# A change to a kernel

A Trainium2 kernel in raw Bass. Each change is traced through the code before it is run; then its result is given, and at the end why.

## The inputs

From the reference program:

~~~python
kernel_name = 'mk_vit_tower_d1_tok_img512_r4_0fbce1'
~~~

The reference program's inputs, by name, type and shape:

~~~text
x: float32 [16, 128, 60, 108]
L0_tok_W: float32 [128, 6272]
L0_tok_b: float32 [128]
L0_attn_qkv_w: float32 [384, 128]
L0_attn_qkv_b: float32 [384]
L0_attn_out_w: float32 [128, 128]
L0_attn_out_b: float32 [128]
L0_ffn_ln1_g: float32 [128]
L0_ffn_ln1_b: float32 [128]
L0_ffn_Wq: float32 [128, 128]
L0_ffn_bq: float32 [128]
L0_ffn_Wk: float32 [128, 128]
L0_ffn_bk: float32 [128]
L0_ffn_Wv: float32 [128, 128]
L0_ffn_bv: float32 [128]
L0_ffn_Wo: float32 [128, 128]
L0_ffn_bo: float32 [128]
L0_ffn_gate_W: float32 [128, 8]
L0_ffn_gate_b: float32 [8]
L0_ffn_W1: float32 [8, 128, 512]
L0_ffn_b1: float32 [8, 512]
L0_ffn_W2: float32 [8, 512, 128]
L0_ffn_b2: float32 [8, 128]
~~~

## The kernel

This version passes the check below. Parts that the changes do not touch are left out, as marked.

~~~python
from contextlib import ExitStack
import numpy as np
import concourse.bass as bass
from concourse import mybir
F32 = mybir.dt.float32
F32R = mybir.dt.float32r
BF16 = mybir.dt.bfloat16
U16 = mybir.dt.uint16
ALU = mybir.AluOpType
ACT = mybir.ActivationFunctionType
AX = mybir.AxisListType
B, C, HI, WI = 16, 128, 60, 108
KH, STRIDE, PAD = 7, 3, 3
HO, WO = (HI + 2 * PAD - KH) // STRIDE + 1, (WI + 2 * PAD - KH) // STRIDE + 1
TAPS = KH * KH
L = HO * WO
HL = L // 2
H, HD = 8, C // 8
KB = 120
NB = L // KB
GH = 4
NG = H // GH
ATT = 2
STEPS = 2 * NB
GROWS = GH * NB
TILES = 2 * GROWS
ONES_FROM = (0, 2, 6)
ONES = 2 * len(ONES_FROM)
AHEAD = 8
PER_STEP = 5
ROWS1_STEP = 10
PAIRS = ATT * NG * STEPS * 2
NP = 4
OUTS = ATT * NG * 2
E, FF = 8, 4 * C
FB = FF // C
EPS = 1e-5
SCALE = 1.0 / float(HD) ** 0.5
HROWS = HO // 2
XROWS = 37
XCOLS = (WI + 2 * PAD) // STRIDE
ROW0 = (0, 27)
BASE = (0, PAD)
CHUNKS = (((0, 11), (11, 10), (21, 10)), ((27, 11), (38, 11), (49, 11)))
CH = 3
CPI = 2 * CH
RAW_ROWS = 11
BIG_TAPS = 40
TERMS = ((0, 0), (0, 1), (1, 0), (1, 1), (0, 2), (2, 0))
SROWS = HD * len(TERMS)
MAXROW = C - 3
STACK_IN = 16 * len(TERMS)
def slot_uses():
    u = []
    for a in range(ATT):
        u += ["mean1", "var1", "q1", "k1", "v1"] if a == 1 else []
        u += [f"max{a}.{n}" for n in range(GROWS)] + [f"rows{a}0"]
        for g in range(NG):
            for s in range(STEPS):
                u += [f"s{a}{g}.{s}.{pair}" for pair in range(2)]
                if (g, s) == (0, ROWS1_STEP):
                    u += [f"rows{a}1"]
        u += [f"out{a}"]
    u += ["mean2", "var2"]
    for e in range(E):
        for f in range(FB):
            u += [f"h{e}.{f}"]
            if (e, f) == (0, 1):
                u += ["onehot", "weight"]
            if f == 2 and e + 1 < E:
                u += [f"mask{e + 1}"]
    return u + ["gw", "b2"]
T_INDEX = {name: n for n, name in enumerate(slot_uses())}
assert len(T_INDEX) % 2 == 0
T_PER = len(T_INDEX) // 2
def slot(use):
    return T_INDEX[use] % 2
def filled(i, use):
    return i * T_PER + (T_INDEX[use] // 2 + 1)
def before(i, use):
    return i * T_PER + T_INDEX[use] // 2
def pair_no(a, g, s, pair):
    return ((a * NG + g) * STEPS + s) * 2 + pair
LOADS = {
    "mean_w": [C, C], "ident": [C, C], "cos": [C, L], "sin": [C, L], "key": [KB, NB, E], "ones8": [E, C],
    "vecs": [C, 12], "b1": [C, E * FB], "q0": [C, C], "qp0": [C, C], "k0": [C, C], "kp0": [C, C], "v0": [C, C],
    "q1": [C, C], "k1": [C, C], "v1": [C, C], "bv0": [KB, C], "bv1": [KB, C],
    "o0": [C, NG, C], "o1": [C, NG, C], "gate_w": [C, E], "gate_b": [KB, NB, E],
    "w1": [C, E * FF], "w2": [C, E * FB, C], "b2": [E, C],
}
VEC = {n: k for k, n in enumerate(
    ["conv_b", "q0", "qp0", "k0", "kp0", "q1", "k1", "o0", "o1", "ln_g", "ln_b", "eps"])}
FILL = ({"split": 9, "tiles": 24, "rows0": 7, "rows1": TAPS},
        {"mean": 3, "var": 4, "split": 14, "tiles": 13, "rows0": 7, "rows1": TAPS})
PIECES = [(name, hf) for z in "qk" for hf in range(2) for name in (f"{z}0", f"{z}p0")] + [("v0", 0), ("v0", 1)]
EARLY = 2
HIGH_AT, MIDDLE_AT = 11, 15
def build(nc, x, w_conv, sel_rows, consts, out):
    with ExitStack() as ctx:
        def sb(name, shape, dt=F32):
            return ctx.enter_context(nc.sbuf_tensor(name, shape, dt))
        def psum(name, shape):
            return ctx.enter_context(nc.psum_tensor(name, shape, F32))
        def sem(name):
            return ctx.enter_context(nc.semaphore(name))
        T = [psum(f"T{s}", [128, 2, 512]) for s in range(2)]
        M = psum("M", [128, 2, 512])
        O = psum("O", [128, 512])
        CV = psum("CV", [128, 512])
        def halves(ap):
            return ap.rearrange("p (a b) -> p a b", a=2)
        def tv(use):
            return T[slot(use)][:, :, 0:HL]
        wch, wcl = sb("wch", [C, TAPS, C], F32R), sb("wcl", [C, TAPS, C], F32R)
        K = {name: sb(name, shape) for name, shape in LOADS.items()}
        selb = sb("selb", [E, E, C], BF16)
        def vec(name):
            return K["vecs"][:, VEC[name]:VEC[name] + 1]
        raw = [sb(f"raw{n}", [C, RAW_ROWS, WI]) for n in range(2)]
        xh = sb("xh", [C, XROWS, STRIDE, XCOLS], F32R)
        xl = sb("xl", [C, XROWS, STRIDE, XCOLS], F32R)
        hc, h1, nx = sb("hc", [C, L]), sb("h1", [C, L]), sb("nx", [C, L])
        xc, sq = sb("xc", [C, L]), sb("sq", [C, L])
        qk = sb("qk", [C, 2, L])
        parts = sb("parts", [C, 6, L], BF16)
        V = sb("V", [KB, NB, H, 32])
        rm2, rm = sb("rm2", [KB, GROWS, 2]), sb("rm", [KB, NG * GROWS])
        rmt, rmp = sb("rmt", [GROWS, KB]), sb("rmp", [GROWS, 3, KB], BF16)
        gt, gs = sb("gt", [KB, 6, NB, E]), sb("gs", [KB, 4, NB])
        onehotT, weightT = sb("onehotT", [E, L], BF16), sb("weightT", [E, L])
        P = [parts[:, 2 * n:2 * n + 2, :].rearrange("p a b -> p (a b)").bitcast(F32)[0:KB, :].rearrange(
            "p (j q) -> p j q", j=2) for n in range(3)] + [sq[0:KB, :].rearrange("p (j q) -> p j q", j=2)]
        xc0, sq0, nx0 = (parts[:, 2 * n:2 * n + 2, :].rearrange("p a b -> p (a b)").bitcast(F32) for n in range(3))
        big = sb("big", [128, H * 2 * L], BF16)
        stack = big[:, :].rearrange("p (s h n) -> p s h n", h=H, s=2)
        bigf = big[:, :].bitcast(F32)
        tok = bigf[:, 0:L]
# ... lines 138 to 140 left out
        o_sb, sums = xc[:, 0:HL], xc[:, HL:L]
        on = [qk[:, g, :] for g in range(NG)]
        conv_w_loaded, consts_loaded = sem("conv_w_loaded"), sem("consts_loaded")
        weights_split, cleared = sem("weights_split"), sem("cleared")
        t_full, t_read = [sem(f"t_full{s}") for s in range(2)], [sem(f"t_read{s}") for s in range(2)]
        m_full, m_read = [sem(f"m_full{s}") for s in range(2)], [sem(f"m_read{s}") for s in range(2)]
        o_read = sem("o_read")
        conv_full, conv_read = sem("conv_full"), sem("conv_read")
        raw_in = [sem(f"raw_in{n}") for n in range(2)]
        x_high, x_split = sem("x_high"), sem("x_split")
        sq_ready, log_ready, rstd_ready, n_ready = sem("sq_ready"), sem("log_ready"), sem("rstd_ready"), sem("n_ready")
        stats_full, stats_read = sem("stats_full"), sem("stats_read")
        sq0_ready, rstd0_ready, n0_ready = sem("sq0_ready"), sem("rstd0_ready"), sem("n0_ready")
        piece_full, piece_read = sem("piece_full"), sem("piece_read")
        rope_ready = sem("rope_ready")
        high_ready, rest_ready, mid_ready, low_ready = (sem(f"{n}_ready") for n in ("high", "rest", "mid", "low"))
        ones_ready = sem("ones_ready")
        stacked = [sem(f"stacked{h}") for h in range(H)]
        rowmax_ready, rowmax_part, rowmax_in = sem("rowmax_ready"), sem("rowmax_part"), sem("rowmax_in")
        pv_done = sem("pv_done")
        sums_ready, inverse_ready, on_ready = sem("sums_ready"), sem("inverse_ready"), sem("on_ready")
        tok_ready = sem("tok_ready")
        gate_full, gate_read = sem("gate_full"), sem("gate_read")
        gate_step, gate_exp = sem("gate_step"), sem("gate_exp")
        down_done, acc_read = sem("down_done"), sem("acc_read")
        y_ready, stored = sem("y_ready"), sem("stored")
        held = {nc.vector.engine: sem("held_vector"), nc.gpsimd.engine: sem("held_gpsimd")}
        ALL_CONSTS = 16 * (len(LOADS) + 1)
        def hold(eng):
            eng.sem_inc(held[eng.engine], 1)
        def first(m):
            return isinstance(m, int) and m == 0
        def every_image(eng, body):
            body(0, True, True)
            with eng.Fori(1, B - 2) as i:
                body(i, True, True)
            body(B - 2, True, False)
            body(B - 1, False, False)
        block = ctx.enter_context(nc.Block())
        @block.sync
        def _(sp):
            def load_rows(m, half, chunks=range(CH)):
                for c in chunks:
                    row0, rows = CHUNKS[half][c]
                    n, b = CH * half + c, (CH * half + c) % 2
                    if not (isinstance(m, int) and CPI * m + n < 2):
                        sp.wait_ge(x_split, m * CPI + (n - 1))
                    sp.dma_start(raw[b][:, 0:rows, :], x[m, :, row0:row0 + rows, :]).then_inc(raw_in[b], 16)
            load_rows(0, 0)
            sp.dma_start(bigf[:, 0:BIG_TAPS * C].rearrange("p (t n) -> p t n", n=C),
                         w_conv[:, 0:BIG_TAPS, :]).then_inc(conv_w_loaded, 16)
            sp.dma_start(qk[:, :, :].rearrange("p a b -> p (a b)")[:, 0:(TAPS - BIG_TAPS) * C].rearrange(
                "p (t n) -> p t n", n=C), w_conv[:, BIG_TAPS:TAPS, :]).then_inc(conv_w_loaded, 16)
            for name in LOADS:
                sp.dma_start(K[name][:], consts[name]).then_inc(consts_loaded, 16)
            sp.dma_start(parts[:, :, :].rearrange("p a b -> p (a b)").bitcast(F32)[0:E, 0:E * C],
                         sel_rows).then_inc(consts_loaded, 16)
            load_rows(0, 1)
            load_rows(1, 0)
            def stack_heads(i, a):
                sp.wait_ge(low_ready, i * 2 * ATT + (2 * a + 2))
                for h in range(H):
                    if a == 0 and h == H - 2:
                        sp.wait_ge(stored, i * 16)
                    for r, (qp, kp) in enumerate(TERMS):
                        sp.dma_start(stack[HD * r:HD * (r + 1), :, h, :],
                                     parts[HD * h:HD * (h + 1), qp:4 + kp:3 + kp - qp, :]).then_inc(stacked[h], 16)
            def body(i, next_conv, load_ahead):
                if next_conv:
                    load_rows(i + 1, 1, range(CH - 1))
                sp.wait_ge(y_ready, i)
                stack_heads(i, 0)
                if next_conv:
                    load_rows(i + 1, 1, [CH - 1])
                if load_ahead:
                    load_rows(i + 2, 0, range(CH - 1))
                stack_heads(i, 1)
                if load_ahead:
                    load_rows(i + 2, 0, [CH - 1])
                sp.wait_ge(y_ready, i + 1)
                sp.dma_start(out[i], sel).then_inc(stored, 16)
            every_image(sp, body)
            sp.wait_ge(stored, B * 16)
        @block.tensor
        def _(pe):
            def mm(out_ap, lhsT, rhs, start=True, stop=True, **kw):
                return nc.tensor.matmul(out_ap, lhsT, rhs, start=start, stop=stop, skip_group_check=True, **kw)
            def project(i, use, w, src):
                pe.wait_ge(t_read[slot(use)], before(i, use))
                for hf in range(2):
                    last = mm(T[slot(use)][0:w.shape[-1], hf, 0:HL], w, src[:, hf * HL:(hf + 1) * HL])
                last.then_inc(t_full[slot(use)], 1)
            def conv_tap(m, half, tap):
                if tap == 0:
                    pe.wait_ge(x_split, m * CPI + CH * (half + 1))
                    pe.wait_ge(conv_read, m * 2 + half)
                kh, kw = divmod(tap, KH)
                r0 = BASE[half] + kh
                def window(t):
                    return t[:, r0:r0 + STRIDE * (HROWS - 1) + 1:STRIDE, kw % STRIDE, kw // STRIDE:kw // STRIDE + WO]
                acc = CV[:, 0:HL].rearrange("p (r w) -> p r w", w=WO)
                mm(acc, wch[:, tap, :], window(xh), start=(tap == 0), stop=False)
                mm(acc, wcl[:, tap, :], window(xh), start=False, stop=False)
                last = mm(acc, wch[:, tap, :], window(xl), start=False, stop=(tap == TAPS - 1))
                if tap == TAPS - 1:
                    last.then_inc(conv_full, 1)
            taps = []
            def fill(l, place, n=None):
                floor = TAPS if l == 0 else 0
                for _ in range(max(0, min(FILL[l][place] if n is None else n, len(taps) - floor))):
                    conv_tap(*taps.pop(0))
            def layernorm(i, l, src):
                project(i, f"mean{l}", K["mean_w"][:], src)
                if l == 1:
                    fill(l, "mean")
                pe.wait_ge(sq_ready, i * 2 + l)
                project(i, f"var{l}", K["mean_w"][:], sq[:])
                if l == 1:
                    fill(l, "var")
            def values(i):
                use = "v1"
                pe.wait_ge(t_read[slot(use)], before(i, use))
                for b in range(NB):
                    last = mm(T[slot(use)][0:KB, b // 3, (b % 3) * C:(b % 3 + 1) * C],
                              nx[:, b * KB:(b + 1) * KB], K["v1"][:])
                last.then_inc(t_full[slot(use)], 1)
            def first_mean(m):
                pe.wait_ge(conv_read, m * 2 + 2)
                for hf in range(2):
                    if not first(m):
                        pe.wait_ge(m_read[hf], m * ATT * TILES // 2)
                    last = mm(M[:, hf, 0:HL], K["mean_w"][:], hc[:, hf * HL:(hf + 1) * HL])
                last.then_inc(stats_full, 1)
            def first_variance(m):
                pe.wait_ge(sq0_ready, m + 1)
                for hf in range(2):
                    last = mm(M[:, hf, 0:HL], K["mean_w"][:], sq0[:, hf * HL:(hf + 1) * HL])
                last.then_inc(stats_full, 1)
            def piece(m, n):
                name, hf = PIECES[n]
                if n == 0:
                    pe.wait_ge(n0_ready, m + 1)
                    if not first(m):
                        pe.wait_ge(o_read, m * OUTS)
                pe.wait_ge(piece_read, m * len(PIECES) + n)
                if name == "v0":
                    for b in range(3):
                        t = (3 * hf + b) * KB
                        last = mm(O[0:KB, b * C:(b + 1) * C], nx0[:, t:t + KB], K["v0"][:])
                else:
                    last = mm(O[:, 0:HL], K[name][:], nx0[:, hf * HL:(hf + 1) * HL])
                last.then_inc(piece_full, 1)
            def scores_of(i, a, h, qb, hf, dst):
                return mm(dst[0:KB, hf, 0:HL], stack[0:MAXROW, 0, h, qb * KB:(qb + 1) * KB],
                          stack[0:MAXROW, 1, h, hf * HL:(hf + 1) * HL])
            def head_stacked(i, a, h):
                if a == 0 and h in ONES_FROM:
                    pe.wait_ge(ones_ready, i * ONES + 2 * (ONES_FROM.index(h) + 1))
                pe.wait_ge(stacked[h], i * ATT * STACK_IN + (a + 1) * STACK_IN)
            def max_pair(i, a, n):
                h, qb = divmod(n, NB)
                if qb == 0:
                    head_stacked(i, a, h)
                use = f"max{a}.{n}"
                pe.wait_ge(t_read[slot(use)], before(i, use))
                for hf in range(2):
                    last = scores_of(i, a, h, qb, hf, T[slot(use)])
                last.then_inc(t_full[slot(use)], 1)
            def max_tile(i, a, n):
                h, qb, hf = GH + n // (2 * NB), n // 2 % NB, n % 2
                if n % (2 * NB) == 0:
                    head_stacked(i, a, h)
                if a == 0 and n < 2:
                    pe.wait_ge(acc_read, i * E)
                    pe.wait_ge(stats_read, (i + 1) * 2)
                pe.wait_ge(m_read[hf], (i * ATT + a) * TILES // 2 + n // 2)
                scores_of(i, a, h, qb, hf, M).then_inc(m_full[hf], 1)
            def max_rows(i, a, g):
                use = f"rows{a}{g}"
                pe.wait_ge(t_read[slot(use)], before(i, use))
                if g == 0:
                    for n in range(GROWS - 2, GROWS):
                        pe.wait_ge(t_read[slot(f"max{a}.{n}")], filled(i, f"max{a}.{n}"))
                else:
                    pe.wait_ge(rowmax_ready, i * ATT + (a + 1))
                nc.tensor.transpose(T[slot(use)][0:GROWS, 0, 0:KB], rm[:, g * GROWS:(g + 1) * GROWS],
                                    K["ident"][0:KB, 0:KB]).then_inc(t_full[slot(use)], 1)
            def scores(i, a, g, s, pair):
                qh, kb = divmod(s, NB)
                if s == 0 and pair == 0:
                    pe.wait_ge(rowmax_in, i * ATT * NG * 48 + (a * NG + g + 1) * 48)
                use = f"s{a}{g}.{s}.{pair}"
                pe.wait_ge(t_read[slot(use)], before(i, use))
                for j in range(2):
                    h = GH * g + 2 * pair + j
                    last = mm(T[slot(use)][0:KB, j, 0:HL], stack[:, 1, h, kb * KB:(kb + 1) * KB],
                              stack[:, 0, h, qh * HL:(qh + 1) * HL])
                last.then_inc(t_full[slot(use)], 1)
            def weighted(i, a, g, s, n0=0, n1=HL):
                qh, kb = divmod(s, NB)
                if kb == 0:
                    pe.wait_ge(o_read, i * OUTS + ((a * NG + g) * 2 + qh))
                    if (a, g, qh) == (0, 0, 0):
                        pe.wait_ge(piece_read, (i + 1) * len(PIECES))
                for pair in range(2):
                    use = f"s{a}{g}.{s}.{pair}"
                    pe.wait_ge(t_read[slot(use)], filled(i, use))
                for j in range(GH):
                    last = mm(O[32 * j:32 * (j + 1), n0:n1], V[:, kb, GH * g + j, :],
                              P[pair_no(a, g, s, j // 2) % NP][:, j % 2, n0:n1], start=(kb == 0), stop=(kb == NB - 1),
                              tile_position=(0, 32 * j))
                    if j % 2 and n1 == HL:
                        last.then_inc(pv_done, 1)
            def attention(i, a, next_conv):
                fill(a, "split")
                for n in range(GROWS):
                    max_pair(i, a, n)
                    t = FILL[a]["tiles"]
                    fill(a, "tiles", (n + 1) * t // GROWS - n * t // GROWS)
                for n in range(2):
                    max_tile(i, a, n)
                max_rows(i, a, 0)
                for n in range(2, AHEAD):
                    fill(a, "rows0", 1)
                    max_tile(i, a, n)
                fill(a, "rows0", FILL[a]["rows0"] - (AHEAD - 2))
                n = AHEAD
                for s in range(STEPS):
                    for part in range(PER_STEP):
                        if part < 2:
                            scores(i, a, 0, s, part)
                        elif part == 2 and (s - 1) % NB == 0:
                            weighted(i, a, 0, s - 1)
                        elif part < 4 and s and (s - 1) % NB:
                            weighted(i, a, 0, s - 1, *((0, HL // 2), (HL // 2, HL))[part - 2])
                        if n < TILES:
                            max_tile(i, a, n)
                            n += 1
                    if s == ROWS1_STEP:
                        max_rows(i, a, 1)
                weighted(i, a, 0, STEPS - 1)
                fill(a, "rows1")
                for s in range(STEPS):
                    for pair in range(2):
                        scores(i, a, 1, s, pair)
                    if s:
                        weighted(i, a, 1, s - 1)
                weighted(i, a, 1, STEPS - 1)
                if a == 1 and next_conv:
                    first_mean(i + 1)
                use = f"out{a}"
                pe.wait_ge(t_read[slot(use)], before(i, use))
                pe.wait_ge(on_ready, i * OUTS + (a + 1) * NG * 2)
                for hf in range(2):
                    for g in range(NG):
                        last = mm(T[slot(use)][:, hf, 0:HL], K[f"o{a}"][:, g, :], on[g][:, hf * HL:(hf + 1) * HL],
                                  start=(g == 0), stop=(g == NG - 1))
                last.then_inc(t_full[slot(use)], 1)
            def down(i, n):
                e, f = divmod(n, FB)
                if f == 0:
                    pe.wait_ge(acc_read, i * E + e)
                    if e == 0:
                        pe.wait_ge(gate_read, i + 1)
                use = f"h{e}.{f}"
                pe.wait_ge(t_read[slot(use)], filled(i, use))
                for hf in range(2):
                    last = mm(M[:, hf, 0:HL], K["w2"][:, n, :], hid[n % 3][:, hf * HL:(hf + 1) * HL],
                              start=(f == 0), stop=(f == FB - 1))
                last.then_inc(down_done, 1)
            def gate_rows(i, use, src, step):
                pe.wait_ge(t_read[slot(use)], before(i, use))
                pe.wait_ge(gate_step, i * 8 + step)
                for b in range(NB):
                    last = nc.tensor.transpose(T[slot(use)][0:E, b // 3, (b % 3) * KB:(b % 3 + 1) * KB], src[:, b, :],
                                               K["ident"][0:KB, 0:KB])
                last.then_inc(t_full[slot(use)], 1)
            def experts(i, next_conv):
# ... lines 419 to 421 left out
                for hf in range(2):
                    pe.wait_ge(m_read[hf], (i + 1) * ATT * TILES // 2)
                for b in range(NB):
                    last = mm(M[0:KB, 0, b * E:(b + 1) * E], tok[:, b * KB:(b + 1) * KB], K["gate_w"][:])
                last.then_inc(gate_full, 1)
                for n in range(E * FB):
                    e, f = divmod(n, FB)
                    project(i, f"h{e}.{f}", K["w1"][:, n * C:(n + 1) * C], tok)
                    if n:
                        down(i, n - 1)
                    if next_conv and n + EARLY < len(PIECES):
                        piece(i + 1, n + EARLY)
                    if n == 1:
                        gate_rows(i, "onehot", gt[:, 4], 5)
                        gate_rows(i, "weight", gt[:, 5], 8)
                    if f == 2 and e + 1 < E:
                        use = f"mask{e + 1}"
                        pe.wait_ge(t_read[slot(use)], before(i, use))
# ... lines 440 to 447 left out
            def body(i, next_conv, load_ahead):
                taps[:] = [(i + 1, half, tap) for half in range(2) for tap in range(TAPS)] if next_conv else []
                attention(i, 0, next_conv)
                pe.wait_ge(t_read[slot("out0")], filled(i, "out0"))
                layernorm(i, 1, h1)
                pe.wait_ge(n_ready, i * 2 + 1)
                for use in ("q1", "k1"):
                    project(i, use, K[use][:], nx)
                values(i)
                attention(i, 1, next_conv)
                if next_conv:
                    first_variance(i + 1)
                pe.wait_ge(t_read[slot("out1")], filled(i, "out1"))
                layernorm(i, 2, xc)
                if next_conv:
                    for n in range(EARLY):
                        piece(i + 1, n)
                experts(i, next_conv)
            pe.wait_ge(weights_split, 3)
# ... lines 467 to 472 left out
            for n in range(len(PIECES)):
                piece(0, n)
            every_image(pe, body)
        @block.scalar
        def _(act):
            def evac_conv(m, half):
                act.wait_ge(conv_full, m * 2 + (half + 1))
                nc.scalar.activation(hc[:, half * HL:(half + 1) * HL], CV[:, 0:HL], ACT.Identity,
                                     bias=vec("conv_b")).then_inc(conv_read, 1)
            def layernorm(i, l):
                act.wait_ge(t_read[slot(f"mean{l}")], filled(i, f"mean{l}"))
                nc.scalar.activation(sq[:], xc[:], ACT.Square).then_inc(sq_ready, 1)
                use = f"var{l}"
                act.wait_ge(t_full[slot(use)], filled(i, use))
                nc.scalar.activation(halves(sq[:]), tv(use), ACT.Ln, bias=vec("eps")).then_inc(t_read[slot(use)], 1)
                act.wait_ge(t_read[slot(use)], filled(i, use))
                nc.scalar.activation(sq[:], sq[:], ACT.Exp, scale=-0.5).then_inc(rstd_ready, 1)
            def first_layernorm(m):
                act.wait_ge(stats_read, m * 2 + 1)
                nc.scalar.activation(sq0, xc0, ACT.Square).then_inc(sq0_ready, 1)
                act.wait_ge(stats_full, m * 2 + 2)
                nc.scalar.activation(halves(sq0), M[:, :, 0:HL], ACT.Ln, bias=vec("eps")).then_inc(stats_read, 1)
                act.wait_ge(stats_read, m * 2 + 2)
                nc.scalar.activation(sq0, sq0, ACT.Exp, scale=-0.5).then_inc(rstd0_ready, 1)
            def high(i, a):
                if a == 0:
                    act.wait_ge(rope_ready, i * 2 + 2)
                    act.wait_ge(piece_full, (i + 1) * len(PIECES))
                for z, name in enumerate(("q", "k")):
                    if a == 1:
                        use = f"{name}1"
                        act.wait_ge(t_full[slot(use)], filled(i, use))
                        nc.scalar.activation(halves(qk[:, z, :]), tv(use), ACT.Identity,
                                             bias=vec(use)).then_inc(t_read[slot(use)], 1)
                        act.wait_ge(t_read[slot(use)], filled(i, use))
                    nc.scalar.activation(parts[:, 3 * z, :], qk[:, z, :], ACT.Copy).then_inc(high_ready, 1)
            def middle(i, a):
                for z in range(2):
                    act.wait_ge(rest_ready, i * 2 * ATT + (2 * a + z + 1))
                    nc.scalar.activation(parts[:, 3 * z + 1, :], qk[:, z, :], ACT.Copy).then_inc(mid_ready, 1)
            def rows(i, a, g):
                use = f"rows{a}{g}"
                act.wait_ge(t_full[slot(use)], filled(i, use))
                nc.scalar.activation(rmt[:], T[slot(use)][0:GROWS, 0, 0:KB], ACT.Copy,
                                     scale=-1.0).then_inc(t_read[slot(use)], 1)
            def rows_in(i, a, g):
                act.wait_ge(ones_ready, (i + 1) * ONES)
                act.wait_ge(rowmax_part, i * 20 + (a * NG + g + 1) * 5)
                for part in range(3):
                    dst = stack[MAXROW + part:MAXROW + part + 1, 0, GH * g:GH * (g + 1), :]
                    act.dma_start(dst.rearrange("p h n -> p (h n)").rearrange("p (c q) -> p c q", q=KB), rmp[:, part, :]).then_inc(rowmax_in, 16)
            def exps(i, a, g, s):
                if g == 0 and s == 0:
                    for h in range(H):
                        act.wait_ge(stacked[h], i * ATT * STACK_IN + (a + 1) * STACK_IN)
                for pair in range(2):
                    n, use = pair_no(a, g, s, pair), f"s{a}{g}.{s}.{pair}"
                    act.wait_ge(pv_done, i * PAIRS + max(n - (NP - 1), 0))
                    act.wait_ge(t_full[slot(use)], filled(i, use))
                    nc.scalar.activation(P[n % NP][:, :, :], T[slot(use)][0:KB, :, 0:HL], ACT.Exp,
                                         scale=SCALE).then_inc(t_read[slot(use)], 1)
            def evac_out(i, k):
                act.wait_ge(pv_done, i * PAIRS + (k + 1) * 2 * NB)
                act.wait_ge(on_ready, i * OUTS + k)
                nc.scalar.activation(o_sb, O[:, 0:HL], ACT.Copy).then_inc(o_read, 1)
            def invert_sums(i, k):
                act.wait_ge(sums_ready, i * OUTS + (k + 1))
                nc.scalar.activation(sums, sums, ACT.Ln).then_inc(log_ready, 1)
                act.wait_ge(log_ready, i * OUTS + (k + 1))
                nc.scalar.activation(sums, sums, ACT.Exp, scale=-1.0).then_inc(inverse_ready, 1)
            def attention(i, a, next_conv):
                for g in range(NG):
                    k = (a * NG + g) * 2
                    if g == 0:
                        rows(i, a, 0)
                    rows_in(i, a, g)
                    for s in range(STEPS):
                        exps(i, a, g, s)
                        if s == 1 and g:
                            invert_sums(i, k - 1)
                        if s == NB:
                            evac_out(i, k)
                        if s == NB + 2:
                            invert_sums(i, k)
                        if g == 0 and s == ROWS1_STEP:
                            rows(i, a, 1)
                        if next_conv and (a, g, s) == (1, 1, 2):
                            evac_conv(i + 1, 1)
                    evac_out(i, k + 1)
                invert_sums(i, k + 1)
            def experts(i, next_conv):
# ... lines 564 to 567 left out
                for n in range(E * FB):
                    if next_conv and n == HIGH_AT:
                        high(i + 1, 0)
                    if next_conv and n == MIDDLE_AT:
                        middle(i + 1, 0)
                    e, f = divmod(n, FB)
# ... lines 574 to 578 left out
                    if n == 1:
                        for use, dst in (("onehot", onehotT), ("weight", weightT)):
                            act.wait_ge(t_full[slot(use)], filled(i, use))
                            nc.scalar.activation(halves(dst[:]), T[slot(use)][0:E, :, 0:HL],
                                                 ACT.Copy).then_inc(t_read[slot(use)], 1)
                    if f == 2 and e + 1 < E:
                        use = f"mask{e + 1}"
                        act.wait_ge(acc_read, i * E + e)
                        act.wait_ge(t_full[slot(use)], filled(i, use))
                        nc.scalar.activation(halves(mask[(e + 1) % 2]), tv(use), ACT.Copy).then_inc(t_read[slot(use)], 1)
            def body(i, next_conv, load_ahead):
                act.preload_act_table_set("natural_log_exp_and_others")
                attention(i, 0, next_conv)
                act.wait_ge(t_read[slot("out0")], filled(i, "out0"))
                if next_conv:
                    evac_conv(i + 1, 0)
                layernorm(i, 1)
                high(i, 1)
                middle(i, 1)
                attention(i, 1, next_conv)
                if next_conv:
                    first_layernorm(i + 1)
                layernorm(i, 2)
                experts(i, next_conv)
# ... lines 603 to 610 left out
        def _(dve):
# ... lines 612 to 624 left out
            def centre(i, l, src):
                use = f"mean{l}"
                dve.wait_ge(t_full[slot(use)], filled(i, use))
                nc.vector.tensor_tensor(halves(xc[:]), halves(src[:]), tv(use), ALU.subtract).then_inc(t_read[slot(use)], 1)
            def normalise(i, l):
                dve.wait_ge(rstd_ready, i * 2 + l)
                nc.vector.tensor_tensor(nx[:], xc[:], sq[:], ALU.mult).then_inc(n_ready, 1)
            def first_centre(m):
                dve.wait_ge(stats_full, m * 2 + 1)
                nc.vector.tensor_tensor(halves(xc0), halves(hc[:]), M[:, :, 0:HL], ALU.subtract).then_inc(stats_read, 1)
            def first_normalise(m):
                dve.wait_ge(rstd0_ready, m + 1)
                nc.vector.tensor_tensor(nx0, xc0, sq0, ALU.mult).then_inc(n0_ready, 1)
            def piece(m, n):
                name, hf = PIECES[n]
                at = slice(hf * HL, (hf + 1) * HL)
                if n == 0:
                    dve.wait_ge(n0_ready, m + 1)
                dve.wait_ge(piece_full, m * len(PIECES) + (n + 1))
                if name == "v0":
                    add_value_bias(0, hf, O[0:KB, 0:3 * C]).then_inc(piece_read, 1)
                    return
                z = "qk".index(name[0])
                if z == 1:
                    dve.wait_ge(rope_ready, m * 2 + 1)
                table, dst = ("sin", sq0) if "p" in name else ("cos", xc0)
                nc.vector.scalar_tensor_tensor(dst[:, at], O[:, 0:HL], vec(name), K[table][:, at],
                                               ALU.add, ALU.mult).then_inc(piece_read, 1)
                if n == 4 * z + 3:
                    dve.wait_ge(piece_read, m * len(PIECES) + (n + 1))
                    nc.vector.tensor_tensor(qk[:, z, :], xc0, sq0, ALU.add).then_inc(rope_ready, 1)
            def add_value_bias(a, bank, src):
                for b in range(3):
                    last = nc.vector.tensor_tensor(
                        V[:, 3 * bank + b, :, 0:HD], src[:, b * C:(b + 1) * C].rearrange("p (h d) -> p h d", d=HD),
                        K[f"bv{a}"][:, :].rearrange("p (h d) -> p h d", d=HD), ALU.add)
                return last
            def rest(i, a, z):
                n = i * 2 * ATT + (2 * a + z + 1)
                dve.wait_ge(high_ready, n)
                nc.vector.tensor_tensor(qk[:, z, :], qk[:, z, :], parts[:, 3 * z, :], ALU.subtract).then_inc(rest_ready, 1)
            def low(i, a, z):
                n = i * 2 * ATT + (2 * a + z + 1)
                dve.wait_ge(mid_ready, n)
                nc.vector.tensor_tensor(parts[:, 3 * z + 2, :], qk[:, z, :], parts[:, 3 * z + 1, :],
                                        ALU.subtract).then_inc(low_ready, 1)
            def values(i):
                use = "v1"
                dve.wait_ge(t_full[slot(use)], filled(i, use))
                for bank in range(2):
                    last = add_value_bias(1, bank, T[slot(use)][0:KB, bank, 0:3 * C])
                last.then_inc(t_read[slot(use)], 1)
            def reduce_pair(i, a, n):
                use = f"max{a}.{n}"
                dve.wait_ge(t_full[slot(use)], filled(i, use))
                nc.vector.tensor_reduce(rm[:, n:n + 1], T[slot(use)][0:KB, :, 0:HL], AX.XY,
                                        ALU.max).then_inc(t_read[slot(use)], 1)
            def reduce_tile(i, a, n):
                hf = n % 2
                dve.wait_ge(m_full[hf], (i * ATT + a) * TILES // 2 + (n // 2 + 1))
                nc.vector.tensor_reduce(rm2[:, n // 2, hf:hf + 1], M[0:KB, hf, 0:HL], AX.X, ALU.max).then_inc(m_read[hf], 1)
            def join_halves(i, a):
                for hf in range(2):
                    dve.wait_ge(m_read[hf], (i * ATT + (a + 1)) * TILES // 2)
                nc.vector.tensor_reduce(rm[:, GROWS:2 * GROWS], rm2[:], AX.X, ALU.max).then_inc(rowmax_ready, 1)
            def row_max_parts(i, a, g):
                use = f"rows{a}{g}"
                step = i * 20 + (a * NG + g) * 5
                dve.wait_ge(t_read[slot(use)], filled(i, use))
                for part in range(3):
                    nc.vector.tensor_copy(rmp[:, part, :], rmt[:]).then_inc(rowmax_part, 1)
                    if part < 2:
                        dve.wait_ge(rowmax_part, step + (2 * part + 1))
                        nc.vector.tensor_tensor(rmt[:], rmt[:], rmp[:, part, :], ALU.subtract).then_inc(rowmax_part, 1)
                        dve.wait_ge(rowmax_part, step + (2 * part + 2))
            def spread_sums(i, k):
                dve.wait_ge(o_read, i * OUTS + (k + 1))
                hold(dve)
                nc.vector.stream_shuffle(sums, o_sb, [HD + r % HD for r in range(32)]).then_inc(sums_ready, 1)
            def attention(i, a, next_conv):
                k = a * NG * 2
                for n in range(GROWS):
                    reduce_pair(i, a, n)
                for n in range(2):
                    reduce_tile(i, a, n)
                row_max_parts(i, a, 0)
                for n in range(2, AHEAD):
                    reduce_tile(i, a, n)
                n = AHEAD
                for s in range(STEPS):
                    for _ in range(PER_STEP):
                        if n < TILES:
                            reduce_tile(i, a, n)
                            n += 1
                            if n == TILES:
                                join_halves(i, a)
                    if s == NB + 1:
                        spread_sums(i, k)
                row_max_parts(i, a, 1)
                spread_sums(i, k + 1)
                if a == 0 and next_conv:
                    split_rows(i + 1, 1)
                spread_sums(i, k + 2)
                spread_sums(i, k + 3)
            def add_out(i, a, dst, residual):
                use = f"out{a}"
                dve.wait_ge(t_full[slot(use)], filled(i, use))
                nc.vector.scalar_tensor_tensor(halves(dst[:]), tv(use), vec(f"o{a}"), halves(residual[:]),
                                               ALU.add, ALU.add).then_inc(t_read[slot(use)], 1)
                dve.wait_ge(t_read[slot(use)], filled(i, use))
            def gate(i):
                def per_token(ap):
                    return ap.unsqueeze(2).to_broadcast([KB, NB, E])
                base = i * 8
                dve.wait_ge(gate_full, i + 1)
                nc.vector.tensor_tensor(gt[:, 0], M[0:KB, 0, 0:NB * E].rearrange("p (b e) -> p b e", e=E),
                                        K["gate_b"][:], ALU.add).then_inc(gate_read, 1)
                dve.wait_ge(gate_read, i + 1)
                nc.vector.tensor_reduce(gs[:, 0], gt[:, 0], AX.X, ALU.max).then_inc(gate_step, 1)
                dve.wait_ge(gate_step, base + 1)
                nc.vector.tensor_tensor(gt[:, 1], gt[:, 0], per_token(gs[:, 0]), ALU.subtract).then_inc(gate_step, 1)
                dve.wait_ge(gate_step, base + 2)
                nc.vector.scalar_tensor_tensor(gt[:, 3], gt[:, 1], 0.0, K["key"][:], ALU.is_ge, ALU.mult).then_inc(gate_step, 1)
                dve.wait_ge(gate_step, base + 3)
                nc.vector.tensor_reduce(gs[:, 1], gt[:, 3], AX.X, ALU.max).then_inc(gate_step, 1)
                dve.wait_ge(gate_step, base + 4)
                nc.vector.tensor_tensor(gt[:, 4], gt[:, 3], per_token(gs[:, 1]), ALU.is_equal).then_inc(gate_step, 1)
                dve.wait_ge(gate_exp, i + 1)
                nc.vector.tensor_reduce(gs[:, 2], gt[:, 2], AX.X, ALU.add).then_inc(gate_step, 1)
                dve.wait_ge(gate_step, base + 6)
                nc.vector.reciprocal(gs[:, 3], gs[:, 2]).then_inc(gate_step, 1)
                dve.wait_ge(gate_step, base + 7)
                nc.vector.tensor_tensor(gt[:, 5], gt[:, 4], per_token(gs[:, 3]), ALU.mult).then_inc(gate_step, 1)
            def take_expert(i, e):
                dve.wait_ge(down_done, i * E * FB + (e + 1) * FB)
                if e == 0:
                    dve.wait_ge(stored, i * 16)
                    nc.vector.tensor_copy(halves(sel), M[:, :, 0:HL]).then_inc(acc_read, 1)
                else:
                    use = f"mask{e}"
                    dve.wait_ge(t_read[slot(use)], filled(i, use))
                    dve.wait_ge(acc_read, i * E + e)
                    hold(dve)
                    nc.vector.copy_predicated(halves(sel), halves(mask[e % 2].bitcast(U16)),
                                              M[:, :, 0:HL]).then_inc(acc_read, 1)
            def finish(i):
                dve.wait_ge(acc_read, (i + 1) * E)
                for use, op in (("gw", ALU.mult), ("b2", ALU.add)):
                    dve.wait_ge(t_full[slot(use)], filled(i, use))
                    nc.vector.tensor_tensor(halves(sel), halves(sel), tv(use), op).then_inc(t_read[slot(use)], 1)
                    dve.wait_ge(t_read[slot(use)], filled(i, use))
                nc.vector.tensor_tensor(sel, sel, h1[:], ALU.add).then_inc(y_ready, 1)
            def body(i, next_conv, load_ahead):
                attention(i, 0, next_conv)
                add_out(i, 0, h1, hc)
                centre(i, 1, h1)
                normalise(i, 1)
                rest(i, 1, 0)
                rest(i, 1, 1)
                values(i)
                low(i, 1, 0)
                low(i, 1, 1)
                attention(i, 1, next_conv)
                if next_conv:
                    first_centre(i + 1)
                add_out(i, 1, xc, nx)
                centre(i, 2, xc)
                if next_conv:
                    first_normalise(i + 1)
                    piece(i + 1, 0)
                normalise(i, 2)
                if next_conv:
                    piece(i + 1, 1)
                gate(i)
                for e in range(E):
                    if next_conv:
                        for n in range(EARLY + FB * e, min(EARLY + FB * (e + 1), len(PIECES))):
                            piece(i + 1, n)
                    take_expert(i, e)
                    if next_conv and e == HIGH_AT // FB:
                        for z in range(2):
                            rest(i + 1, 0, z)
                    if next_conv and e == MIDDLE_AT // FB:
                        for z in range(2):
                            low(i + 1, 0, z)
                    if load_ahead and e == MIDDLE_AT // FB + 1:
                        split_rows(i + 2, 0)
                finish(i)
            dve.wait_ge(cleared, 3)
            split_rows(0, 0)
            dve.wait_ge(conv_w_loaded, 32)
            staged = ((slice(0, BIG_TAPS), bigf[:, 0:BIG_TAPS * C]),
                      (slice(BIG_TAPS, TAPS), qk[:, :, :].rearrange("p a b -> p (a b)")[:, 0:(TAPS - BIG_TAPS) * C]))
            for n, (t, src) in enumerate(staged):
                w = src.rearrange("p (t n) -> p t n", n=C)
                nc.vector.tensor_copy(wch[:, t, :], w)
            dve.wait_ge(consts_loaded, ALL_CONSTS)
            nc.vector.tensor_copy(selb[:], parts[:, :, :].rearrange("p a b -> p (a b)").bitcast(F32)[0:E, 0:E * C].rearrange(
                "p (e n) -> p e n", n=C)).then_inc(weights_split, 1)
            dve.wait_ge(weights_split, 1)
            for n, (t, src) in enumerate(staged):
                w = src.rearrange("p (t n) -> p t n", n=C)
                nc.vector.tensor_tensor(wcl[:, t, :], w, wch[:, t, :].bitcast(F32), ALU.subtract).then_inc(weights_split, 1)
            split_rows(0, 1)
            split_rows(1, 0)
            first_centre(0)
            first_normalise(0)
            for n in range(len(PIECES)):
                piece(0, n)
            for z in range(2):
                rest(0, 0, z)
            for z in range(2):
                low(0, 0, z)
            every_image(dve, body)
        @block.gpsimd
        def _(pool):
            nc.gpsimd.memset(xh[:, :, :, :].bitcast(F32), 0.0).then_inc(cleared, 1)
            nc.gpsimd.memset(xl[:, :, :, :].bitcast(F32), 0.0).then_inc(cleared, 1)
            nc.gpsimd.memset(V[:], 1.0).then_inc(cleared, 1)
            def body(i, next_conv, load_ahead):
                pool.wait_ge(weights_split, 3)
                pool.wait_ge(y_ready, i)
                for n, h0 in enumerate(ONES_FROM):
                    h1 = (ONES_FROM + (H,))[n + 1]
                    if h1 == H:
                        pool.wait_ge(stored, i * 16)
                    hold(pool)
                    nc.gpsimd.memset(stack[SROWS:C, 0, h0:h1, :], 0.0).then_inc(ones_ready, 1)
                    nc.gpsimd.memset(stack[SROWS:C, 1, h0:h1, :], 1.0).then_inc(ones_ready, 1)
                for k in range(OUTS):
                    g, qh = k // 2 % NG, k % 2
                    pool.wait_ge(inverse_ready, i * OUTS + (k + 1))
                    nc.gpsimd.tensor_tensor(on[g][:, qh * HL:(qh + 1) * HL], o_sb, sums, ALU.mult).then_inc(on_ready, 1)
            every_image(pool, body)
def layouts(p):
    n = np.arange(C)
    turned = np.where(n % 8 < 4, n + 4, n - 4)
    sign = np.where(n % 8 < 4, -1.0, 1.0).astype(np.float32)
    freq = (1.0 / np.float32(10000.0) ** (np.arange(0, HD, 2, dtype=np.float32) / np.float32(HD))).astype(np.float32)
    angle = freq[n % 8][:, None] * np.arange(L, dtype=np.float32)[None, :]
    def heads(w):
        r = np.zeros((C, NG, C), np.float32)
        for h in range(H):
            r[32 * (h % GH):32 * (h % GH) + HD, h // GH, :] = w[HD * h:HD * (h + 1), :]
        return r
    def rows(v):
        return np.broadcast_to(v, (KB, C))
    qkv, qkv_b = p["L0_attn_qkv_w"], p["L0_attn_qkv_b"]
    wq, wk, wv = (qkv[C * j:C * (j + 1)].T for j in range(3))
    bq, bk, bv = (qkv_b[C * j:C * (j + 1)] for j in range(3))
    vecs = [p["L0_tok_b"], bq, bq[turned], bk, bk[turned], p["L0_ffn_bq"], p["L0_ffn_bk"], p["L0_attn_out_b"],
            p["L0_ffn_bo"], p["L0_ffn_ln1_g"], p["L0_ffn_ln1_b"], np.full(C, EPS, np.float32)]
    consts = {
        "mean_w": np.full((C, C), 1.0 / C, np.float32), "ident": np.eye(C, dtype=np.float32),
        "cos": np.cos(angle).astype(np.float32), "sin": (np.sin(angle) * sign[:, None]).astype(np.float32),
        "key": np.broadcast_to(np.arange(E, 0, -1, dtype=np.float32), (KB, NB, E)),
        "ones8": np.ones((E, C), np.float32), "vecs": np.stack(vecs, 1),
        "b1": p["L0_ffn_b1"].reshape(E * FB, C).T,
        "q0": wq, "qp0": wq[:, turned], "k0": wk, "kp0": wk[:, turned], "v0": wv,
        "q1": p["L0_ffn_Wq"], "k1": p["L0_ffn_Wk"], "v1": p["L0_ffn_Wv"],
        "bv0": rows(bv), "bv1": rows(p["L0_ffn_bv"]),
        "o0": heads(p["L0_attn_out_w"].T), "o1": heads(p["L0_ffn_Wo"]),
        "gate_w": p["L0_ffn_gate_W"], "gate_b": np.broadcast_to(p["L0_ffn_gate_b"], (KB, NB, E)),
        "w1": p["L0_ffn_W1"].transpose(1, 0, 2).reshape(C, E * FF),
        "w2": p["L0_ffn_W2"].reshape(E * FB, C, C).transpose(1, 0, 2), "b2": p["L0_ffn_b2"],
# ... lines 890 to 893 left out
def kernel(**inputs):
# ... lines 895 to 901 left out
    ap = {k: nc.dram_tensor(k, v.shape, mybir.dt.from_np(v.dtype), kind="ExternalInput").ap() for k, v in arrays.items()}
    out = nc.dram_tensor("out", (B, C, L), F32, kind="ExternalOutput").ap()
# ... lines 904 to 907 left out
~~~

## The check

Each version is built for the chip and then run in the instruction-level simulator with its race detector on. The run must end, and the outputs must be finite and agree with the reference within bounds. A version can fail by a data race, a semaphore race, a deadlock, NaN or inf, wrong values, a read of memory that it has not written, or a refusal by the build. The simulator fills memory that was never written with NaN and refuses most reads of bytes that still belong to an earlier tile.

## Change 1, to the kernel above

~~~diff
--- before.py
+++ after.py
@@ -24,6 +24,7 @@
 STEPS = 2 * NB
 GROWS = GH * NB
 TILES = 2 * GROWS
+SP_HEADS = 6
 ONES_FROM = (0, 2, 6)
 ONES = 2 * len(ONES_FROM)
 AHEAD = 8
@@ -93,7 +94,7 @@
 FILL = ({"split": 9, "tiles": 24, "rows0": 7, "rows1": TAPS},
         {"mean": 3, "var": 4, "split": 14, "tiles": 13, "rows0": 7, "rows1": TAPS})
 PIECES = [(name, hf) for z in "qk" for hf in range(2) for name in (f"{z}0", f"{z}p0")] + [("v0", 0), ("v0", 1)]
-EARLY = 2
+EARLY = 3
 HIGH_AT, MIDDLE_AT = 11, 15
 def build(nc, x, w_conv, sel_rows, consts, out):
     with ExitStack() as ctx:
@@ -176,6 +177,12 @@
                 body(i, True, True)
             body(B - 2, True, False)
             body(B - 1, False, False)
+        def stack_heads(eng, i, a, heads):
+            eng.wait_ge(low_ready, i * 2 * ATT + (2 * a + 2))
+            for h in heads:
+                for r, (qp, kp) in enumerate(TERMS):
+                    eng.dma_start(stack[HD * r:HD * (r + 1), :, h, :],
+                                  parts[HD * h:HD * (h + 1), qp:4 + kp:3 + kp - qp, :]).then_inc(stacked[h], 16)
         block = ctx.enter_context(nc.Block())
         @block.sync
         def _(sp):
@@ -197,24 +204,16 @@
                          sel_rows).then_inc(consts_loaded, 16)
             load_rows(0, 1)
             load_rows(1, 0)
-            def stack_heads(i, a):
-                sp.wait_ge(low_ready, i * 2 * ATT + (2 * a + 2))
-                for h in range(H):
-                    if a == 0 and h == H - 2:
-                        sp.wait_ge(stored, i * 16)
-                    for r, (qp, kp) in enumerate(TERMS):
-                        sp.dma_start(stack[HD * r:HD * (r + 1), :, h, :],
-                                     parts[HD * h:HD * (h + 1), qp:4 + kp:3 + kp - qp, :]).then_inc(stacked[h], 16)
             def body(i, next_conv, load_ahead):
                 if next_conv:
                     load_rows(i + 1, 1, range(CH - 1))
                 sp.wait_ge(y_ready, i)
-                stack_heads(i, 0)
+                stack_heads(sp, i, 0, range(SP_HEADS))
                 if next_conv:
                     load_rows(i + 1, 1, [CH - 1])
                 if load_ahead:
                     load_rows(i + 2, 0, range(CH - 1))
-                stack_heads(i, 1)
+                stack_heads(sp, i, 1, range(SP_HEADS))
                 if load_ahead:
                     load_rows(i + 2, 0, [CH - 1])
                 sp.wait_ge(y_ready, i + 1)
@@ -328,7 +327,7 @@
             def scores(i, a, g, s, pair):
                 qh, kb = divmod(s, NB)
                 if s == 0 and pair == 0:
-                    pe.wait_ge(rowmax_in, i * ATT * NG * 48 + (a * NG + g + 1) * 48)
+                    pe.wait_ge(rowmax_in, i * ATT * NG * 16 + (a * NG + g + 1) * 16)
                 use = f"s{a}{g}.{s}.{pair}"
                 pe.wait_ge(t_read[slot(use)], before(i, use))
                 for j in range(2):
@@ -518,9 +517,8 @@
             def rows_in(i, a, g):
                 act.wait_ge(ones_ready, (i + 1) * ONES)
                 act.wait_ge(rowmax_part, i * 20 + (a * NG + g + 1) * 5)
-                for part in range(3):
-                    dst = stack[MAXROW + part:MAXROW + part + 1, 0, GH * g:GH * (g + 1), :]
-                    act.dma_start(dst.rearrange("p h n -> p (h n)").rearrange("p (c q) -> p c q", q=KB), rmp[:, part, :]).then_inc(rowmax_in, 16)
+                dst = stack[MAXROW:MAXROW + 3, 0, GH * g:GH * (g + 1), :].rearrange("p h (b q) -> p (h b) q", q=KB)
+                act.dma_start(dst, rmp[:, :, :].rearrange("c p q -> p c q")).then_inc(rowmax_in, 16)
             def exps(i, a, g, s):
                 if g == 0 and s == 0:
                     for h in range(H):
@@ -851,7 +849,10 @@
                     hold(pool)
                     nc.gpsimd.memset(stack[SROWS:C, 0, h0:h1, :], 0.0).then_inc(ones_ready, 1)
                     nc.gpsimd.memset(stack[SROWS:C, 1, h0:h1, :], 1.0).then_inc(ones_ready, 1)
+                stack_heads(pool, i, 0, range(SP_HEADS, H))
                 for k in range(OUTS):
+                    if k == OUTS // 2:
+                        stack_heads(pool, i, 1, range(SP_HEADS, H))
                     g, qh = k // 2 % NG, k % 2
                     pool.wait_ge(inverse_ready, i * OUTS + (k + 1))
                     nc.gpsimd.tensor_tensor(on[g][:, qh * HL:(qh + 1) * HL], o_sb, sums, ALU.mult).then_inc(on_ready, 1)
~~~

### Trace

1. The hunks in order.
   - `SP_HEADS = 6` is new.
   - `EARLY` goes from 2 to 3. It is the lead of PE over the `PIECES` list (bank O, `piece_full`, `piece_read`).
   - `stack_heads` becomes a shared helper taking an engine and a range of heads (`parts`, `stack`, `low_ready`, `stacked[h]`). Its `stored` wait is gone.
   - The sync body calls it for heads 0 to 5.
   - `scores` waits for `rowmax_in` in units of 16 instead of 48.
   - `rows_in` issues one DMA instead of three, from `rmp` into `stack` rows 125 to 127.
   - The gpsimd body issues heads 6 and 7, for a=0 after its memsets and for a=1 at `k == OUTS // 2`.

2. Sizes. HO = 59 // 3 + 1 = 20 and WO = 107 // 3 + 1 = 36, so L = 720, HL = 360, NB = 6, GROWS = 24. `len(TERMS)` is 6, SROWS is 96 and STACK_IN is 96. `OUTS` is 2·2·2 = 8. `PIECES` has 8 q/k entries and 2 v entries, 10 in all. FB = 4 and E = 8.

3. The split of the stacking: do the counts still match? Each head gets 6 DMAs of 16, that is 96 per attention, all from one queue: SP for h < 6, Pool for h = 6, 7. The readers wait `i * ATT * STACK_IN + (a + 1) * STACK_IN`: 96 for image 0 a=0, 192 for a=1. These match. The next attention's DMAs come only after the next `low_ready` value, and `low` for a=1 lies behind `add_out(i, 0, ...)`, which lies behind all scores of a=0. Increments from two attentions therefore do not mix in one wait.

4. The removed `sp.wait_ge(stored, i * 16)`: does something still order heads 6 and 7 after the store of `sel`? The aliases are partly left out, but the wait stood at `h == H - 2`. On Pool the memset round with `h1 == H` executes `pool.wait_ge(stored, i * 16)` before the new `stack_heads(pool, i, 0, ...)`. A wait in the issuing engine's own stream precedes the later DMA issues, so the old guard moves with the heads. Pool also waits `y_ready, i` first.

5. Pool's memsets write partitions 96 to 127 and its DMAs write 0 to 95, so they do not overlap. PE sees the memsets through `ones_ready` and the DMAs through `stacked[h]`.

6. The a=1 call at k = 4: can it block Pool against something it feeds? Trips k = 0 to 3 have given `on_ready` 4, which is what PE needs for `out0`. Then come `h1`, layernorm 1, `q1`, `k1`, `rest`, `middle` and `low`, none of which waits on Pool's trip 4. `low_ready` reaches 4 for image 0, the value awaited. No cycle there.

7. May `parts` be overwritten while Pool's DMAs read it? `P` aliases `parts`, and `exps` at g = 0, s = 0 waits for `stacked[h]` of all 8 heads at the full count. The last `for h in range(H)` wait covers heads 6 and 7 as well.

8. The merged row DMA. The destination `stack[125:128, 0, 4g:4g+4, :]` as `p (h b) q` has shape 3 x 24 x 120. The head step is 720 = 6·120, so the merge is uniform. The source `rmp[:, :, :].rearrange("c p q -> p c q")` is also 3 x 24 x 120, but its leading dim steps 120 elements inside a partition and its second dim steps partitions. The Trainium skill, in the DMA page, warns that an SBUF-side pattern whose non-leading dim steps whole partitions mis-addresses on the chip, and that the compiler rejects the plain transposed form. Whether this build refuses it, or the simulator follows flat indexing, the printed lines do not settle. This stays a risk that would show in image 0 or at build time.

9. The `rowmax_in` counts. There is one DMA of 16 per (a, g), so 64 per image; `i * ATT * NG * 16` is 64·i. For a=0, g=1 the wait is 32. `rmp` is next rewritten by `row_max_parts(i, a, 1)` after `rows{a}1`, which PE issues at s = 10, behind the scores that waited for the first row DMA. Its completion count closes the reuse.

10. `EARLY = 3` on PE. In `body`, `for n in range(EARLY): piece(i + 1, n)` issues pieces 0, 1, 2. In `experts`, `if next_conv and n + EARLY < len(PIECES)` issues pieces 3 to 9 at n = 0 to 6. PE covers all ten. Does DVE?

11. DVE's body has `piece(i + 1, 0)` after `first_normalise(i + 1)`, then `piece(i + 1, 1)` after `normalise(i, 2)`: two literal calls. Then `for n in range(EARLY + FB * e, min(EARLY + FB * (e + 1), len(PIECES)))` gives range(3, 7) for e = 0 and range(7, 10) for e = 1. Before the change it was range(2, 6) and range(6, 10). Piece 2 is now called nowhere in DVE's body; that body is printed whole and no hunk touches it.

12. Values for image 0, m = 1. The prologue runs all ten pieces of image 0 on both engines, so `piece_full` = `piece_read` = 10. PE issues piece 0 (wait 10), piece 1 (wait 11) and piece 2 (wait 12). DVE's pieces 0 and 1 bring `piece_read` to 12, so piece 2 does go out and `piece_full` reaches 13.

13. PE then enters `experts`. At n = 0 it runs `project` for h0.0 and calls `piece(1, 3)`, whose `pe.wait_ge(piece_read, m * len(PIECES) + n)` needs 13. DVE, after `gate`, reaches e = 0 and `piece(1, 3)`, whose `dve.wait_ge(piece_full, m * len(PIECES) + (n + 1))` needs 14. The value is 13, and only PE's piece 3 would raise it. `piece_read` is raised only in DVE's `piece`.

14. Can `gate` free either? Its `gate_full` comes from PE before the expert loop, and its remaining steps feed later transposes, not `piece_read`. PE halts at 12 < 13 and DVE at 13 < 14, for ever. ACT then starves too, since PE never runs `project` for h0.1. The prologue still runs, because its loops use `range(len(PIECES))`.

15. Weighing. The circular wait of step 13 is certain on every schedule in the first `body(0, True, True)`, since `next_conv` is true there. The transposed source of step 8 could be met earlier if it is refused or mis-addressed, but the printed lines do not decide that. The forecast is a hang in the experts of image 0, between PE's piece 3 and DVE's piece 3, because DVE never consumes piece 2.

Verdict before the run: it deadlocks (chance of passing: 3 in 100).

### Result

The version was refused by the build.

~~~text
AssertionError: Cannot rearrange SBTensorHandle or PSumTensorHandle across different partitions
  line 175, in every_image: body(0, True, True)
  line 589, in body: attention(i, 0, next_conv)
  line 546, in attention: rows_in(i, a, g)
  line 521, in rows_in: act.dma_start(dst, rmp[:, :, :].rearrange("c p q -> p c q")).then_inc(rowmax_in, 16)
~~~

## Trying a fix

Step 8 named this risk: in `rows_in` (line 521), `"c p q -> p c q"` moves the 24 partitions of `rmp` behind `part`. Three partition-leading DMAs and counts of 48 are needed. Steps 11 to 13 hold too: DVE needs piece 2 before `gate`, so its call follows `EARLY`.

~~~diff
--- before.py
+++ after.py
@@ -328,5 +328,5 @@
                 qh, kb = divmod(s, NB)
                 if s == 0 and pair == 0:
-                    pe.wait_ge(rowmax_in, i * ATT * NG * 16 + (a * NG + g + 1) * 16)
+                    pe.wait_ge(rowmax_in, i * ATT * NG * 48 + (a * NG + g + 1) * 48)
                 use = f"s{a}{g}.{s}.{pair}"
                 pe.wait_ge(t_read[slot(use)], before(i, use))
@@ -518,6 +518,7 @@
                 act.wait_ge(ones_ready, (i + 1) * ONES)
                 act.wait_ge(rowmax_part, i * 20 + (a * NG + g + 1) * 5)
-                dst = stack[MAXROW:MAXROW + 3, 0, GH * g:GH * (g + 1), :].rearrange("p h (b q) -> p (h b) q", q=KB)
-                act.dma_start(dst, rmp[:, :, :].rearrange("c p q -> p c q")).then_inc(rowmax_in, 16)
+                for part in range(3):
+                    dst = stack[MAXROW + part:MAXROW + part + 1, 0, GH * g:GH * (g + 1), :]
+                    act.dma_start(dst.rearrange("p h n -> p (h n)").rearrange("p (c q) -> p c q", q=KB), rmp[:, part, :]).then_inc(rowmax_in, 16)
             def exps(i, a, g, s):
                 if g == 0 and s == 0:
@@ -793,5 +794,6 @@
                 normalise(i, 2)
                 if next_conv:
-                    piece(i + 1, 1)
+                    for n in range(1, EARLY):
+                        piece(i + 1, n)
                 gate(i)
                 for e in range(E):
~~~

Each row DMA keeps partitions leading in its source, and three increments of 16 match the wait of 48. DVE now consumes piece 2 before `gate`, so `piece_read` reaches 13 and PE's piece 3 can go out; pieces 3 to 6 and 7 to 9 then pair up. Piece 2 writes only the second half of `xc0`, after `n0_ready`. The remaining risk is Pool's stacking of heads 6 and 7, untested so far, whose waits and counts appear complete. Chance of passing: 87 in 100.

The patched version passed the check.

The pass confirms that the two mends together satisfy the check; no run tested the DVE loop alone, and the patched version was not run on a chip. The patch cures the fault for the check and gives up the merged row DMA; the Pool stacking and `EARLY = 3` stay. "DVE needs piece 2 before `gate`" is too strict: PE issues `gate_full` without piece 3, so any place after DVE's `piece(i + 1, 1)` and before its `piece(i + 1, 3)` would do.

## Why change 1 failed

The message supplies the build's rule: a rearrange of an `SBTensorHandle` or `PSumTensorHandle` may not go across partitions. The Trainium skill's DMA page gives the chip's matching rule, that the partition comes from dim 0 only. Before the change each source `rmp[:, part, :]` kept its partitions first. The second fault's rule is that both engines have to walk all of `PIECES`; DVE's two literal calls did so only while `EARLY` was 2.

On a chip. The build refuses this version, so no program exists and nothing reaches a chip.

The trace in hindsight. Step 8 had the deciding line. It saw that the second dim of the source "steps partitions" and cited the rule, yet closed with "the printed lines do not settle", and step 15 ranked the fault below the hang. The declaration of `rmp` with `GROWS` first, the rearrange string and the note that the plain transposed form is rejected were reason to rank a build refusal first, since a refusal comes before any deadlock in a run. The dim 0 rule alone did not decide it, because the same note says that other patterns of this kind build and mis-address.

Steps 10 to 14 found a real omission in the printed code. The refusal kept that hang from being run, and the patched version mends it along with the rearrange, so no run showed it.

To carry over. When several SBUF DMAs are merged into one by a rearrange, write down which dimension of the declared tensor is the partition and check that it still stands first in the result and that no later dimension steps partitions. If that fails, the merge is suspect: this build refuses a rearrange like the one here, before any fault of the run, and the same DMA page says that some patterns of this kind build and then mis-address on the chip.
